# A change to a kernel

A Trainium2 kernel in raw Bass. Each change is traced through the code before it is run; then its result is given, and at the end why.

## The inputs

The reference program's inputs, by name, type and shape:

~~~text
x: float32 [8, 128, 512]
ctx_4096: float32 [8, 128, 512]
pos_BxS2: int32 [8, 128]
mask_BxSxS2_ik0: int32 [8, 128, 128]
g_xattn: float32 [1]
g_ffn: float32 [1]
L0_xattn_Wq: float32 [512, 4096]
L0_xattn_Wk: float32 [512, 1024]
L0_xattn_Wv: float32 [512, 1024]
L0_xattn_Wo: float32 [4096, 512]
L0_ffn_w12: float32 [1024, 512]
L0_ffn_b12: float32 [1024]
L0_ffn_w3: float32 [512, 512]
L0_ffn_b3: float32 [512]
~~~

## The kernel

This version passes the check below. Parts that the changes do not touch are left out, as marked.

~~~python
import concourse.bass as bass
import numpy as np
from concourse import mybir
from contextlib import ExitStack
F32 = mybir.dt.float32
F32R = mybir.dt.float32r
I32 = mybir.dt.int32
ALU = mybir.AluOpType
ACT = mybir.ActivationFunctionType
B, S, E = 8, 128, 512
H, KVH, D = 32, 8, 128
GH = H // KVH
# ... lines 13 to 61 left out
def build(nc, x, ctx, pos, mask, g_x, g_f, Wq, Wk, Wv, Wo, w12, b12, w3, b3, out):
# ... lines 63 to 66 left out
    p_dram = nc.dram_tensor("p_scratch", [4 * 128, GH * S], F32, kind="Internal").ap()
    v_dram = nc.dram_tensor("v_scratch", [2 * KVH * 2 * 128, HB * D], F32, kind="Internal").ap()
# ... lines 69 to 80 left out
    with es:
# ... lines 82 to 84 left out
        wq_hi, wq_lo = place("wq_hi", [128, GH, KT * 128], F32R), place("wq_lo", [128, GH, KT * 128], F32R)
        wo_hi, wo_lo = place("wo_hi", [128, GH, E], F32R), place("wo_lo", [128, GH, E], F32R)
        raw = place("raw", [128, RAW, 512], F32)
        rope = place("rope", [128, 2, TOK], F32)
        mfill = place("mfill", [128, B, S], F32)
        q32 = place("q32", [128, 2, GH, HT], F32)
        q_hi, q_lo = place("q_hi", [128, 2, GH, S], F32R), place("q_lo", [128, 2, GH, S], F32R)
        k_parts = place("k_parts", [128, 2, HB, 2 * S], F32R)
# ... lines 93 to 95 left out
        prob = place("prob", [128, 2, GH, S], F32)
        pT_hi, pT_lo = place("pT_hi", [128, 2, GH, S], F32R), place("pT_lo", [128, 2, GH, S], F32R)
        o_hi, o_lo = place("o_hi", [128, 2, GH, S], F32R), place("o_lo", [128, 2, GH, S], F32R)
# ... lines 99 to 104 left out
        p32 = place("p32", [128, 2, GH * S], F32)
# ... lines 106 to 109 left out
        mask_raw = place("mask_raw", [128, B, S], I32, at["prob"])
        vs_hi = place("vs_hi", [128, 4, 512], F32R, at["q32"])
        vs_lo = place("vs_lo", [128, 4, 512], F32R, at["q32"] + 8192)
        wo1_hi = place("wo1_hi", [128, GH, E], F32R, at["cT_hi"])
        wo1_lo = place("wo1_lo", [128, GH, E], F32R, at["cT_hi"] + 8192)
# ... lines 115 to 120 left out
        ks_parts = place("ks_parts", [128, 2, HB, 2 * S], F32R, at["o_hi"])
# ... lines 122 to 125 left out
        p_blk = place("p_blk", [128, 2, GH * S], F32, at["k32"])
        s_blk = place("s_blk", [128, 2, GH * S], F32, at["cT_lo"])
        s32 = place("s32", [128, 2, GH * S], F32, at["cT_lo"] + 4096)
        mfill2 = place("mfill2", [128, B, S], F32, at["cT_lo"] + 8192)
# ... lines 130 to 133 left out
        rrow = [small[:, 16:20], small[:, 20:24]]
# ... lines 135 to 148 left out
        s_parts = s_banks[:, :].rearrange("p (h two k) -> p h two k", h=GH, two=2)
        up_bank = [f_bank[0][:, :], f_bank[1][:, :], s_banks[:, 0:512], s_banks[:, 512:1024]]
        v_bank = [t_bank, pv_bank]
        def sems(*names):
            return (sem(n) for n in names)
# ... lines 154 to 167 left out
        pos_loaded, mask_loaded, gate_loaded, bias_loaded, bias3_loaded = sems("pos_loaded", "mask_loaded", "gate_loaded", "bias_loaded", "bias3_loaded")
        out_stored = sem("out_stored")
        ident_zero, ident_done = sems("ident_zero", "ident_done")
        dve_small, act_small = sems("dve_small", "act_small")
        dve_go = sem("dve_go")
        dve_st, dve_newton, dve_shift = sems("dve_st", "dve_newton", "dve_shift")
        act_xn = sem("act_xn")
        pe_tile, act_tile, dve_tile = sems("pe_tile", "act_tile", "dve_tile")
        act_whi, pool_wlo, dve_wlo = sems("act_whi", "pool_wlo", "dve_wlo")
        pe_kq, dve_rot, pool_rope = sems("pe_kq", "dve_rot", "pool_rope")
        act_khi, pool_klo = sems("act_khi", "pool_klo")
# ... lines 179 to 185 stand in the diff
        pe_out, dve_acc = sems("pe_out", "dve_acc")
        dve_ftile, act_fhi, pool_flo = sems("dve_ftile", "act_fhi", "pool_flo")
        pe_up, act_silu, dve_gate, act_ghi, dve_glo = sems("pe_up", "act_silu", "dve_gate", "act_ghi", "dve_glo")
        dve_b3, pe_down, dve_out = sems("dve_b3", "pe_down", "dve_out")
# ... lines 190 to 194 left out
        def n_of(gg, c, k):
            return 16 * gg + 2 * c + k
        def unit(c, k, d):
            return (2 * c + k + d) // 2, (2 * c + k + d) % 2
        def u(n):
            return n // 16, n // 2 % 8, n % 2
        def on_pe(n):
            return n < HEAD_T or n >= 4 * UNITS - TAIL_T
        def turned(n):
            return ST0 <= n < ST1
# ... lines 205 to 214 left out
        def by_q_block(ap):
            return ap.rearrange("p (i h r) -> p i h r", i=4, h=GH)
# ... lines 217 to 266 left out
        def wq_src(group, h):
            return Wq[:, bass.ds(group * (GH * D) + h * D, D)].rearrange("(t p) c -> p t c", p=128)
        def wo_src(group, h):
            return Wo[bass.ds(group * (GH * D) + h * D, D), :]
        def pair_chunks(gg, c):
            p = 8 * gg + c if isinstance(gg, int) else None
            r, odd, G1 = c % 4, (c // 4 + 1) % 2, 2 * gg + c // 4 + 1
            last = p is not None and G1 >= KVH
            def wq_chunk(G, h):
                return 16 + 8 * G + h + 1, h, 16 * (2 + G + 1), wq_parts(h), (pe_kq, KBLOCKS + 8 * G - 4 + h + 1)
            def wo_chunk(G, h):
                return 16 + 8 * G + 4 + h + 1, 4 + h, 16 * (2 + G + 1), wo_parts(odd, h), (dve_acc, 8 * (G - 1) + 2)
            if last:
                return []
            if r == 0:
                return ([wq_chunk(G1, 0)] if p == 0 else []) + [wq_chunk(G1, 1), wq_chunk(G1, 2)]
            if r == 1:
                return [wq_chunk(G1, 3), wo_chunk(G1, 0)]
            if r == 2:
                return [wo_chunk(G1, 1), wo_chunk(G1, 2)]
            return [wo_chunk(G1, 3)] + ([] if p is not None and G1 + 1 >= KVH else [wq_chunk(G1 + 1, 0)])
# ... lines 288 to 322 left out
        def _(sp):
# ... lines 324 to 350 left out
            v_rows = v_dram.rearrange("(h g t p) c -> h g t p c", h=2, g=KVH, t=2)
# ... lines 352 to 362 left out
            def load_v(half, group):
                for t, part in enumerate((v_hi, v_lo)):
                    sp.dma_start(f32(part[:, half].rearrange("p b d -> p (b d)")),
                                 v_dram[bass.ds(group * 256 + (2 * half * KVH + t) * 128, 128), :]).then_inc(v_loaded[half], 16)
            kk = vi = 0
            for i, blk in enumerate(STAGE):
# ... lines 369 to 374 left out
                elif blk[0] == "V":
# ... lines 376 to 390 left out
            def load_chunk(o, G):
                sp.wait_ge(pool_wlo, pool_split(16 + 8 * (G - 1) + o))
                dst = raw[:, o, :]
                if o < 4:
                    dst = dst.rearrange("p (t c) -> p t c", t=KT)
                sp.dma_start(dst, wq_src(G, o) if o < 4 else wo_src(G, o - 4)).then_inc(raw_loaded[o], 16)
            def next_unit(half, G):
                sp.wait_ge(pe_score, 8 * (G - 1) + 4 * half + 4)
                load_k(half, G)
                sp.wait_ge(pe_pv, 8 * (G - 1) + 4 * half + 4)
                load_v(half, G)
            def store_p(gg, c, k):
                n = n_of(gg, c, k)
# ... lines 404 to 406 left out
            def load_p(gg, c, k):
                n = n_of(gg, c, k)
# ... lines 409 to 415 left out
            def next_k(half, G):
                sp.wait_ge(pe_score, 8 * (G - 1) + 4 * half + 4)
                load_k(half, G)
            def next_v(half, G):
                sp.wait_ge(pe_pv, 8 * (G - 1) + 4 * half + 4)
                load_v(half, G)
            def store_s(n):
                k, slot = n % 2, n % 4
                sp.wait_ge(dve_sblk, n + 1 - ST0)
                sp.dma_start(s_dram[slot * 128:(slot + 1) * 128, :], s_blk[:, k, :]).then_inc(s_stored[k], 16)
            def load_s(n):
                k, slot, m = n % 2, n % 4, (n - ST0) // 2
                sp.wait_ge(s_stored[k], 16 * (m + 1))
                if m:
# ... lines 430 to 458 stand in the diff
                load_chunk(o, 1)
            load_chunk(0, 2)
# ... lines 461 to 471 left out
            def ffn_load(t):
# ... lines 473 to 476 left out
                elif t == RAW:
# ... lines 478 to 488 left out
            next_v(0, KVH - 1)
            ffn_load(4)
            next_k(1, KVH - 1)
            ffn_load(5)
            next_v(1, KVH - 1)
# ... lines 494 to 512 left out
        def _(pe):
# ... lines 514 to 524 left out
            def tile(what, b):
# ... lines 526 to 531 left out
                elif what == "x":
# ... lines 533 to 555 left out
            def v_block(vi):
                b, j = vi % 8, vi // 8
                tk = slice(b * S, (b + 1) * S)
# ... lines 559 to 567 left out
            def q_block(gg, e, r=None):
                bank = (e if r is None else r) % 2
                r = KBLOCKS + 16 * gg + e if r is None else r
                if isinstance(gg, int) and 16 * gg + e < 8:
                    s = WQ_CHUNK[e % 4]
                else:
                    s = 16 * gg + 16 + 8 * (e // 8) + e % 4
                pe.wait_ge(act_whi, s + 1)
                pe.wait_ge(pool_wlo, pool_split(s))
                pe.wait_ge(dve_rot, r - 1)
                hi, lo = wq_parts(e % 4)
                half = (e // 4) % 2
                tk = slice(half * HT, (half + 1) * HT)
                for k in range(KT):
                    w = slice(k * 128, (k + 1) * 128)
                    mm = three(f_bank[bank][:, :], (hi[:, w], lo[:, w]), (xT_hi[:, k, tk], xT_lo[:, k, tk]), k == 0, k == KT - 1)
                mm.then_inc(pe_kq, 1)
# ... lines 585 to 599 left out
            for i, blk in enumerate(STAGE[:-1]):
# ... lines 601 to 605 left out
                elif blk[0] == "V":
                    v_block(vi)
                    vi += 1
                else:
                    if blk[1] == 0:
                        tiles_done(tile_of("x", 7))
                    q_block(0, blk[1], r)
# ... lines 613 to 615 left out
            def scores(gg, c, k):
                n = n_of(gg, c, k)
# ... lines 618 to 622 left out
                if turned(n):
# ... lines 624 to 627 left out
                    three(s_banks[:, 512 * k:512 * k + 512], (k_parts[:, half, b, 0:S], k_parts[:, half, b, S:2 * S]),
# ... lines 629 to 632 left out
                elif n >= 1:
                    pe.wait_ge(dve_mask, n)
                for h in range(GH):
                    nc.tensor.matmul(s_banks[:, 256 * h:256 * (h + 1)], q_hi[:, k, h, :], k_parts[:, half, b, :], start=True, stop=False)
                    mm = nc.tensor.matmul(s_banks[:, 256 * h:256 * h + 128], q_lo[:, k, h, :], k_parts[:, half, b, 0:128], start=False, stop=True)
# ... lines 638 to 644 stand in the diff
                    pe.wait_ge(act_pThi, n)
                    pe.wait_ge(dve_pTlo, turn_of(n) - 1)
                transpose4(t_bank, lambda h: prob[:, k, h, :]).then_inc(pe_pT, 1)
            def pv(gg, c, k):
                n = n_of(gg, c, k)
# ... lines 650 to 662 left out
            def out_proj(gg, c, k):
                n = n_of(gg, c, k)
                s = 16 * gg + 16 + 8 * (c // 4) + GH + 3
                pe.wait_ge(act_ohi, n + 1)
                pe.wait_ge(dve_olo, n + 1)
                pe.wait_ge(act_whi, s + 1)
                pe.wait_ge(pool_wlo, pool_split(s))
                bank = bank_of_out(gg, c, k)
                if bank is not o_bank[k]:
                    pe.wait_ge(dve_rot, ROTS - 1 + k)
                elif isinstance(gg, int) and 8 * gg + c == PAIRS - 1:
                    pe.wait_ge(dve_acc, n - 1)
                else:
                    pe.wait_ge(dve_acc, n + 1)
                for h in range(GH):
                    mm = three(bank[:, :], (o_hi[:, k, h, :], o_lo[:, k, h, :]), wo_parts((c // 4) % 2, h), h == 0, h == GH - 1)
# ... lines 679 to 687 stand in the diff
            scores(0, 0, 1)
            prob_transpose(0, 0, 0)
            q_block(0, 6)
            pv(0, 0, 0)
            q_block(0, 7)
            scores(0, 1, 0)
            prob_transpose(0, 0, 1)
            q_block(0, 8)
            scores(0, 1, 1)
            pv(0, 0, 1)
# ... lines 698 to 704 stand in the diff
                pe.wait_ge(act_xn, B + b + 1)
                if b < 2:
                    pe.wait_ge(dve_mask, 8 * KVH)
                elif b < 4:
                    tiles_done(H_T + b - 2)
                elif b == 4:
                    pe.wait_ge(act_pThi, 8 * KVH)
                    pe.wait_ge(dve_pTlo, HEAD_T + TAIL_T)
                elif b == 5:
                    pe.wait_ge(act_ohi, 8 * KVH)
                    pe.wait_ge(dve_olo, 8 * KVH)
                else:
                    pe.wait_ge(dve_acc, 8 * KVH + b - 5)
                transpose4(h_bank(b), lambda k: xnorm2[:, b % 4, k * 128:(k + 1) * 128]).then_inc(pe_tile, 1)
            def up(half, m):
# ... lines 720 to 724 left out
                elif i == 0:
                    pe.wait_ge(dve_acc, 8 * KVH)
# ... lines 727 to 735 left out
            def down(half, b):
# ... lines 737 to 746 left out
                for m in range(4):
                    ts = slice(b * 128, (b + 1) * 128)
# ... lines 749 to 778 stand in the diff
            out_proj(3, 3, 0)
            pv(3, 4, 0)
            out_proj(3, 3, 1)
# ... lines 782 to 784 left out
            out_proj(3, 4, 0)
# ... lines 786 to 788 left out
            out_proj(3, 4, 1)
# ... lines 790 to 792 left out
            out_proj(3, 5, 0)
# ... lines 794 to 796 left out
            out_proj(3, 5, 1)
            prob_transpose(3, 7, 0)
            pv(3, 6, 1)
            out_proj(3, 6, 0)
            prob_transpose(3, 7, 1)
            pv(3, 7, 0)
            out_proj(3, 6, 1)
# ... lines 804 to 806 left out
            out_proj(3, 7, 0)
            h_tile(2)
            h_tile(3)
            out_proj(3, 7, 1)
# ... lines 811 to 831 left out
        def _(act):
            act.dma_start(pos_raw[:, :], pos.rearrange("b s -> s b"), allow_slow_non_contiguous=True).then_inc(pos_loaded, 16)
            def hi(dst, src, s):
                nc.scalar.activation(dst, src, ACT.Copy).then_inc(s, 1)
# ... lines 836 to 843 left out
            def first_chunk(s):
# ... lines 845 to 847 left out
                elif s in WQ_CHUNK:
                    act.wait_ge(pe_v, 8)
                elif s >= 20:
                    act.wait_ge(pe_v, 16)
                hi(first_dst(s)[0], raw[:, s % RAW, :], act_whi)
            def split_chunk(done, slot, loaded, dst, free):
                act.wait_ge(raw_loaded[slot], loaded)
                act.wait_ge(*free)
                hi(dst[0], raw[:, slot, :], act_whi)
            def k_hi_copy(kk):
# ... lines 858 to 860 left out
                hi(ks_parts[:, kk % 2, :, 0:S], k4(k32[:, kk % 2]), act_khi)
# ... lines 862 to 869 left out
            def normalise(dst, b):
                nc.scalar.activation(dst, resid[:, b, :], ACT.Identity, bias=shift[:, b:b + 1], scale=rstd[:, b:b + 1]).then_inc(act_xn, 1)
# ... lines 872 to 877 left out
            def q_hi_copy(gg, c, k):
                n = n_of(gg, c, k)
                b = 2 * (c % 2) + k
                if isinstance(n, int) and n < 2:
                    act.wait_ge(pool_rope, ROT_ORDER.index(("Q", 3)) + 1)
                else:
                    act.wait_ge(pool_rope, KBLOCKS + 16 * gg + 4 * (c // 2) + 4)
                if isinstance(n, int) and n < 2:
                    act.wait_ge(pe_kq, ROT_ORDER.index(("K", 6 + n, 1)) + 1)
                else:
                    act.wait_ge(pe_score, n - 1)
                hi(q_hi[:, k], q32[:, (c // 2) % 2, :, b * S:(b + 1) * S], act_qhi)
            def exps(gg, c, k):
                n = n_of(gg, c, k)
                act.wait_ge(dve_mask, n + 1)
                for h in range(GH):
# ... lines 894 to 899 stand in the diff
                    act.wait_ge(pe_pT, turn_of(n))
                else:
# ... lines 902 to 908 left out
            def o_hi_copy(gg, c, k):
                n = n_of(gg, c, k)
                act.wait_ge(pe_pv, n + 1)
                if isinstance(n, int) and n < 2:
                    act.wait_ge(k_stored[0], 16 * KBLOCKS // 2)
                    act.wait_ge(k_stored[1], 16 * KBLOCKS // 2)
                else:
                    act.wait_ge(pe_out, n - 1)
                hi(o_hi[:, k], k4(pv_bank[:, :]), act_ohi)
# ... lines 918 to 925 left out
            for i, blk in enumerate(STAGE):
# ... lines 927 to 931 left out
                if i == 34:
                    q_hi_copy(0, 0, 0)
                if i == 35:
                    q_hi_copy(0, 0, 1)
# ... lines 936 to 947 left out
                    nc.scalar.activation(small[:, 24:26], graw, ACT.Tanh).then_inc(act_small, 1)
            def ffn_hi(t):
# ... lines 950 to 959 stand in the diff
                act.wait_ge(pe_kq, ROT_ORDER.index(("K", KVH - 1, 1)) + 1)
# ... lines 961 to 966 stand in the diff
            split_chunk(*pair_chunks(0, 0)[1])
            exps(0, 0, 1)
# ... lines 969 to 984 stand in the diff
                act.wait_ge(dve_shift, 2 + b // 4)
                if b >= 4:
                    act.wait_ge(pe_tile, H_T + b - 4 + 1)
                nc.scalar.activation(xnorm2[:, b % 4, :].rearrange("p (k i a) -> p i k a", k=4, i=4), resid[:, b, :].rearrange("p (i k a) -> p i k a", i=4, k=4),
                                     ACT.Identity, bias=shift[:, b:b + 1], scale=rstd[:, b:b + 1]).then_inc(act_xn, 1)
# ... lines 990 to 1001 left out
            def gated_hi(i):
                a_hi = wo_hi if i < 4 else act1_hi
                act.wait_ge(dve_gate, i + 1)
                if i == 0:
                    act.wait_ge(pe_out, 8 * (KVH - 1))
# ... lines 1007 to 1023 stand in the diff
            q_hi_copy(3, 4, 0)
# ... lines 1025 to 1069 stand in the diff
            h_norm(2)
            h_copy(0)
            h_copy(1)
            o_hi_copy(3, 7, 1)
# ... lines 1074 to 1106 left out
        def _(pool):
# ... lines 1108 to 1121 left out
            def split_chunk(done, slot, loaded, dst, free):
                pool.wait_ge(act_whi, done)
                minus(dst[1], raw[:, slot, :], f32(dst[0]), pool_wlo)
            def add_k(r, kk):
# ... lines 1126 to 1131 left out
                if turned(8 * group + 4 * half):
                    dst, c, s = apart(dst), together(c), together(s)
                nc.gpsimd.tensor_tensor(dst, c, s, ALU.add).then_inc(pool_rope, 1)
            def k_lo_split(kk):
                pool.wait_ge(act_khi, kk + 1)
                minus(ks_parts[:, kk % 2, :, S:2 * S], k4(k32[:, kk % 2]), f32(ks_parts[:, kk % 2, :, 0:S]), pool_klo)
            def add_q(gg, e, r=None):
                ts = (e if r is None else r) % 2
                pool.wait_ge(dve_rot, (KBLOCKS + 16 * gg + e if r is None else r) + 1)
                if isinstance(gg, int) and 16 * gg + e < 8:
                    pool.wait_ge(pe_tile, tile_of("ctx", 7) + 1)
                    pool.wait_ge(v_stored[e % 4], v_stores(e % 4, 16))
                else:
                    pool.wait_ge(act_qhi, 16 * gg + 4 * (e // 4) - 4)
                    pool.wait_ge(pool_qlo, 16 * gg + 4 * (e // 4) - 4)
                dst, c, s = q32[:, (e // 4) % 2, e % 4, :], t_cos[:, ts, :], t_sin[:, ts, :]
                if turned(16 * gg + 4 * (e // 4)):
                    dst, c, s = apart(dst), together(c), together(s)
                nc.gpsimd.tensor_tensor(dst, c, s, ALU.add).then_inc(pool_rope, 1)
            def q_lo_split(gg, c, k):
# ... lines 1152 to 1160 stand in the diff
                nc.gpsimd.tensor_tensor(heads_by_q_block(pT_lo[:, k]), by_q_block(p32[:, k]), heads_by_q_block(f32(pT_hi[:, k])),
                                        ALU.subtract).then_inc(pool_pTlo, 1)
            for b in range(6):
# ... lines 1164 to 1168 left out
            kk = r = 0
            for i, blk in enumerate(STAGE):
                if i == 34:
# ... lines 1172 to 1178 stand in the diff
                if blk[0] == "K":
                    add_k(r, kk)
                    r += 1
                elif blk[0] == "Q":
                    add_q(0, blk[1], r)
                    r += 1
                for s in SPLITS_AT.get(i, []):
# ... lines 1186 to 1259 stand in the diff
            ffn_lo(10)
            ffn_lo(11)
        @block.vector
        def _(dve):
            dve.sem_inc(dve_acc, 2)
            dve.wait_ge(pos_loaded, 16)
            nc.vector.tensor_scalar(posf, pos_raw[:, :], 0.0, float(MAX_POS), ALU.is_lt, ALU.mult).then_inc(dve_small, 1)
# ... lines 1267 to 1280 left out
            def inv_std_begin(b0, b1, done):
                v, y = var[:, b0:b1], rstd[:, b0:b1]
                newton_op(nc.vector.tensor_scalar(v, mv[:, b0:b1, 1], EPS, None, ALU.add), done + 1)
                newton_op(nc.vector.tensor_scalar(y.bitcast(I32), v.bitcast(I32), -0.5, float(0x5F3759DF), ALU.mult, ALU.add), done + 2)
            def newton_step(b0, b1, done, step):
                v, y, t = var[:, b0:b1], rstd[:, b0:b1], newton[:, b0:b1]
                done += 2 + 3 * step
                newton_op(nc.vector.scalar_tensor_tensor(out=t, in0=y, scalar=-0.5, in1=y, op0=ALU.mult, op1=ALU.mult), done + 1)
                newton_op(nc.vector.tensor_tensor(t, t, v, ALU.mult), done + 2)
                newton_op(nc.vector.scalar_tensor_tensor(out=y, in0=t, scalar=1.5, in1=y, op0=ALU.add, op1=ALU.mult), done + 3)
# ... lines 1291 to 1294 left out
            def shifts(b0, b1):
                nc.vector.scalar_tensor_tensor(out=shift[:, b0:b1], in0=mv[:, b0:b1, 0], scalar=-1.0, in1=rstd[:, b0:b1],
                                               op0=ALU.mult, op1=ALU.mult).then_inc(dve_shift, 1)
# ... lines 1298 to 1306 left out
            def times(dst, a, b_, scaled):
                if scaled:
                    return nc.vector.scalar_tensor_tensor(out=dst, in0=a, scalar=SCORE_SCALE, in1=b_, op0=ALU.mult, op1=ALU.mult)
                return nc.vector.tensor_tensor(dst, a, b_, ALU.mult)
            def rot_cos(r, ts, half, scaled, fixed):
# ... lines 1312 to 1316 left out
                elif fixed and r == 2:
# ... lines 1318 to 1323 left out
            def cos_q(gg, e):
                rot_cos(KBLOCKS + 16 * gg + e, e % 2, (e // 4) % 2, False, False)
            def sin_q(e):
                rot_sin(e % 2, (e // 4) % 2, False)
# ... lines 1328 to 1342 left out
            for i, blk in enumerate(STAGE[:-1]):
# ... lines 1344 to 1366 left out
                if i == 14:
                    dve.wait_ge(mask_loaded, 16)
                    nc.vector.tensor_scalar(mfill[:, :, :], mask_raw[:, :, :], 0.0, MASKED, ALU.is_equal, ALU.mult).then_inc(dve_small, 1)
            def prob_free(n):
                if HEAD_T <= n < HEAD_T + 2:
                    dve.wait_ge(pe_pT, n - 1)
                elif n - 2 >= 4 * UNITS - TAIL_T:
                    dve.wait_ge(pe_pT, turn_of(n - 2))
                elif n >= HEAD_T:
                    dve.wait_ge(dve_pblk, n - 1 - HEAD_T)
            def score_blocks(gg, c, k):
                n = n_of(gg, c, k)
# ... lines 1379 to 1381 left out
                nc.vector.transpose(s_blk[:, k, :].rearrange("p (i h a) -> p i h a", i=4, h=GH),
                                    s_banks[:, 512 * k:512 * k + 512].rearrange("p (h i b) -> p i h b", h=GH, i=4)).then_inc(dve_sblk, 1)
            def mask_turned(gg, c, k):
                n = n_of(gg, c, k)
                dve.wait_ge(s_loaded[k], 16 * ((n - ST0) // 2 + 1))
                prob_free(n)
                if n == ST0:
                    dve.wait_ge(act_mask2, 1)
                scores = s32[:, k, :].rearrange("p (j h a) -> p h j a", j=4, h=GH)
                fill = mfill2[:, n % B, :].rearrange("p (j a) -> p j a", j=4)
                for h in range(GH):
                    op = nc.vector.tensor_tensor_reduce(prob[:, k, h, :].rearrange("p (j a) -> p j a", j=4), scores[:, h], fill, 1.0, HUGE,
                                                        ALU.add, ALU.min, nmin[k][:, h:h + 1])
                op.then_inc(dve_mask, 1)
            def mask_first(gg, c, k):
                n = n_of(gg, c, k)
# ... lines 1398 to 1402 left out
                nc.vector.tensor_tensor(prob[:, k], s_parts[:, :, 1, :], mfill[:, b, :].unsqueeze(1).to_broadcast([128, GH, S]),
                                        ALU.add).then_inc(dve_masked, 1)
            def mask_rest(gg, c, k):
                n = n_of(gg, c, k)
                dve.wait_ge(dve_masked, masked_turn(n))
                dve.sem_inc(dve_go, 1)
                for h in range(GH):
                    op = nc.vector.tensor_tensor_reduce(prob[:, k, h, :], s_parts[:, h, 0, :], prob[:, k, h, :], 1.0, HUGE,
                                                        ALU.add, ALU.min, nmin[k][:, h:h + 1])
                op.then_inc(dve_mask, 1)
            def mask_scores(gg, c, k):
                mask_first(gg, c, k)
                mask_rest(gg, c, k)
            def recip(gg, c, k):
                dve.wait_ge(act_exp, n_of(gg, c, k) + 1)
# ... lines 1418 to 1424 stand in the diff
                    dve.wait_ge(p_stored[k], 16 * swap_turn(gg, c) - 16)
                keys = prob[:, k].rearrange("p h (j a) -> p j h a" if turned(n) else "p h (a j) -> p j h a", j=4)
                nc.vector.transpose(p_blk[:, k, :].rearrange("p (j h b) -> p j h b", j=4, h=GH),
                                    keys).then_inc(dve_pblk, 1)
            def pT_lo_split(gg, c, k):
                dve.wait_ge(act_pThi, n_of(gg, c, k) + 1)
                lo(pT_lo[:, k], k4(t_bank[:, :]), pT_hi[:, k], dve_pTlo)
            def o_lo_split(gg, c, k):
                dve.wait_ge(act_ohi, n_of(gg, c, k) + 1)
                lo(o_lo[:, k], k4(pv_bank[:, :]), o_hi[:, k], dve_olo)
            def add_out(gg, c, k):
                b = (2 * c + k) % B
                dve.wait_ge(pe_out, n_of(gg, c, k) + 1)
# ... lines 1438 to 1452 stand in the diff
            def h_lo(b):
                dve.wait_ge(act_tile, H_T + b + 1)
# ... lines 1455 to 1457 left out
            mask_scores(0, 0, 0)
# ... lines 1459 to 1461 left out
            cos_q(0, 5)
            mask_scores(0, 0, 1)
            pT_lo_split(0, 0, 0)
            sin_q(5)
            recip(0, 0, 1)
            cos_q(0, 6)
            sin_q(6)
            o_lo_split(0, 0, 0)
            cos_q(0, 7)
            mask_scores(0, 1, 0)
            pT_lo_split(0, 0, 1)
            sin_q(7)
# ... lines 1474 to 1480 stand in the diff
            p_blocks(0, 1, 1)
            add_out(0, 0, 0)
            score_blocks(0, 2, 0)
            cos_q(0, 9)
            sin_q(9)
# ... lines 1486 to 1493 left out
            def gate(i):
# ... lines 1495 to 1498 left out
                nc.vector.scalar_tensor_tensor(out=t_sin[:, i % 2, :], in0=up_bank[2 * (i % 2) + 1], scalar=b12_col[:, 4 + i % 4:5 + i % 4],
                                               in1=t_cos[:, i % 2, :], op0=ALU.add, op1=ALU.mult).then_inc(dve_gate, 1)
# ... lines 1501 to 1504 left out
            def bias3(n):
                if n == 0:
                    dve.wait_ge(bias3_loaded, 16)
                dve.wait_ge(dve_acc, 8 * KVH + 2)
                nc.vector.scalar_tensor_tensor(out=resid[:, n, :], in0=b3_row[:, :], scalar=tg_f, in1=resid[:, n, :],
                                               op0=ALU.mult, op1=ALU.add).then_inc(dve_b3, 1)
            def result(n):
                dve.wait_ge(pe_down, n + 1)
# ... lines 1513 to 1563 stand in the diff
            mask_scores(3, 5, 1)
            add_out(3, 3, 0)
            recip(3, 5, 0)
            ffn_tile(6)
            o_lo_split(3, 4, 0)
            add_out(3, 3, 1)
            recip(3, 5, 1)
            mask_scores(3, 6, 0)
            o_lo_split(3, 4, 1)
# ... lines 1573 to 1576 left out
            mask_scores(3, 6, 1)
            o_lo_split(3, 5, 0)
# ... lines 1579 to 1581 left out
            mask_scores(3, 7, 0)
            h_stats(1)
            o_lo_split(3, 5, 1)
# ... lines 1585 to 1587 left out
            mask_scores(3, 7, 1)
            o_lo_split(3, 6, 0)
# ... lines 1590 to 1596 left out
            o_lo_split(3, 6, 1)
# ... lines 1598 to 1601 left out
            o_lo_split(3, 7, 0)
# ... lines 1603 to 1607 left out
            o_lo_split(3, 7, 1)
# ... lines 1609 to 1682 left out
~~~

## The check

Each version is built for the chip and then run in the instruction-level simulator with its race detector on. The run must end, and the outputs must be finite and agree with the reference within bounds. A version can fail by a data race, a semaphore race, a deadlock, NaN or inf, wrong values, a read of memory that it has not written, or a refusal by the build. The simulator fills memory that was never written with NaN and refuses most reads of bytes that still belong to an earlier tile.

## Change 1, to the kernel above

~~~diff
--- before.py
+++ after.py
@@ -179,7 +179,7 @@
         pe_v, act_vhi, dve_vlo = sems("pe_v", "act_vhi", "dve_vlo")
         act_qhi, pool_qlo = sems("act_qhi", "pool_qlo")
         pe_score, dve_masked, dve_mask = sems("pe_score", "dve_masked", "dve_mask")
-        act_exp, dve_recip, pool_norm = sems("act_exp", "dve_recip", "pool_norm")
+        act_exp, dve_recip, act_norm = sems("act_exp", "dve_recip", "act_norm")
         pe_pT, dve_pblk, act_pThi = sems("pe_pT", "dve_pblk", "act_pThi")
         dve_pTlo, pool_pTlo = sems("dve_pTlo", "pool_pTlo")
         pe_pv, act_ohi, dve_olo = sems("pe_pv", "act_ohi", "dve_olo")
@@ -430,29 +430,32 @@
                     sp.wait_ge(dve_mask, n - 1)
                 sp.dma_start(s32[:, k, :].rearrange("p (j x) -> p j x", j=4),
                              s_dram[slot * 128:(slot + 1) * 128, :].rearrange("(j b) (i x) -> (b i) j x", j=4, i=4)).then_inc(s_loaded[k], 16)
+            def load_next_chunk(n):
+                G, r, k = n // 8, n // 2 % 4, n % 2
+                if k == 0 and G + 2 < KVH:
+                    load_chunk(2 * r + 1, G + 2)
+                elif k == 1 and r < 3 and G + 2 < KVH:
+                    load_chunk(2 * r + 2, G + 2)
+                elif k == 1 and r == 3 and G + 3 < KVH:
+                    load_chunk(0, G + 3)
             def step(n):
                 G, r, k = n // 8, n // 2 % 4, n % 2
+                if turned(n + 1):
+                    store_s(n + 1)
                 if n >= 1 and not on_pe(n - 1):
                     load_p(*u(n - 1))
-                if k == 0 and G + 2 < KVH:
-                    load_chunk(2 * r + 1, G + 2)
-                if turned(n + 1):
-                    store_s(n + 1)
-                if k == 1:
-                    if r < 3 and G + 2 < KVH:
-                        load_chunk(2 * r + 2, G + 2)
-                    elif r == 3 and G + 3 < KVH:
-                        load_chunk(0, G + 3)
-                    if r == 0 and G > 0:
-                        next_v(1, G)
-                    if r == 1:
-                        next_k(0, G + 1)
-                    if r == 3:
-                        next_k(1, G + 1)
-                elif r == 3:
-                    next_v(0, G + 1)
                 if turned(n + 1):
                     load_s(n + 1)
+                if n >= 1:
+                    load_next_chunk(n - 1)
+                if k == 1 and r == 0 and G > 0:
+                    next_v(1, G)
+                if k == 1 and r == 1:
+                    next_k(0, G + 1)
+                if k == 0 and r == 3:
+                    next_v(0, G + 1)
+                if k == 1 and r == 3:
+                    next_k(1, G + 1)
                 if not on_pe(n):
                     store_p(*u(n))
             for o in range(4, 8):
@@ -638,7 +641,7 @@
                 mm.then_inc(pe_score, 1)
             def prob_transpose(gg, c, k):
                 n = n_of(gg, c, k)
-                pe.wait_ge(pool_norm, n + 1)
+                pe.wait_ge(act_norm, n + 1)
                 if n == 0:
                     pe.wait_ge(dve_vlo, 16)
                 elif n > 4 * UNITS - TAIL_T or n < HEAD_T:
@@ -679,9 +682,9 @@
                 mm.then_inc(pe_out, 1)
             def step(n):
                 scores(*u(n + 1))
+                q_block(0, n + 6)
+                out_proj(*u(n - 3))
                 pv(*u(n - 2))
-                q_block(0, n + 6)
-                out_proj(*u(n - 2))
             scores(0, 0, 0)
             q_block(0, 4, len(ROT_ORDER) - 1)
             q_block(0, 5)
@@ -698,7 +701,6 @@
             out_proj(0, 0, 0)
             q_block(0, 9)
             scores(0, 2, 0)
-            out_proj(0, 0, 1)
             for n in range(4, 52):
                 step(n)
             def h_tile(b):
@@ -749,30 +751,31 @@
                     mm = three(o_bank[n % 2][:, :], (a_hi[:, m, ts], a_lo[:, m, ts]), (wq_hi[:, m, :], wq_lo[:, m, :]), m == 0, m == 3)
                 mm.then_inc(pe_down, 1)
             pv(3, 1, 0)
-            q_block(3, 10)
+            out_proj(3, 0, 1)
+            q_block(0, 58)
             scores(3, 2, 1)
-            q_block(3, 11)
+            q_block(0, 59)
             pv(3, 1, 1)
             out_proj(3, 1, 0)
             pv(3, 2, 0)
             out_proj(3, 1, 1)
             prob_transpose(3, 2, 1)
             scores(3, 3, 0)
-            q_block(3, 12)
+            q_block(0, 60)
             scores(3, 3, 1)
             pv(3, 2, 1)
-            q_block(3, 13)
+            q_block(0, 61)
             prob_transpose(3, 3, 0)
             scores(3, 4, 0)
             out_proj(3, 2, 0)
             scores(3, 4, 1)
             prob_transpose(3, 3, 1)
-            q_block(3, 14)
+            q_block(0, 62)
             out_proj(3, 2, 1)
             pv(3, 3, 0)
             prob_transpose(3, 4, 0)
             scores(3, 5, 0)
-            q_block(3, 15)
+            q_block(0, 63)
             pv(3, 3, 1)
             scores(3, 5, 1)
             prob_transpose(3, 4, 1)
@@ -894,6 +897,11 @@
                     e = nc.scalar.activation(prob[:, k, h, :], prob[:, k, h, :], ACT.Exp, bias=nmin[k][:, h:h + 1],
                                              scale=-1.0, accum_out=psum_row[k][:, h:h + 1])
                 e.then_inc(act_exp, 1)
+            def norm(gg, c, k):
+                act.wait_ge(dve_recip, n_of(gg, c, k) + 1)
+                for h in range(GH):
+                    p = nc.scalar.activation(prob[:, k, h, :], prob[:, k, h, :], ACT.Copy, scale=rrow[k][:, h:h + 1])
+                p.then_inc(act_norm, 1)
             def pT_hi_copy(gg, c, k):
                 n = n_of(gg, c, k)
                 if on_pe(n):
@@ -950,10 +958,11 @@
                 act.wait_ge(dve_ftile, t + 1)
                 hi(ffn_parts(t)[0], ffn_f32(t), act_fhi)
             def step(n):
-                o_hi_copy(*u(n - 2))
+                o_hi_copy(*u(n - 3))
+                q_hi_copy(*u(n + 2))
                 exps(*u(n))
+                norm(*u(n))
                 split_chunk(*pair_chunks(*u(n)[:2])[n % 2])
-                q_hi_copy(*u(n + 2))
                 pT_hi_copy(*u(n - 1))
             def mask_columns():
                 act.wait_ge(pe_v, 16)
@@ -961,6 +970,7 @@
                 act.wait_ge(dve_small, 4)
                 nc.scalar.activation(mfill2[:, :, :].rearrange("p b (j a) -> p b a j", j=4), mfill[:, :, :].rearrange("p b (a j) -> p b a j", j=4),
                                      ACT.Copy).then_inc(act_mask2, 1)
+            norm(0, 0, 0)
             q_hi_copy(0, 1, 0)
             pT_hi_copy(0, 0, 0)
             split_chunk(*pair_chunks(0, 0)[0])
@@ -969,16 +979,18 @@
             q_hi_copy(0, 1, 1)
             o_hi_copy(0, 0, 0)
             split_chunk(*pair_chunks(0, 0)[2])
+            norm(0, 0, 1)
             pT_hi_copy(0, 0, 1)
             exps(0, 1, 0)
             split_chunk(*pair_chunks(0, 1)[0])
-            o_hi_copy(0, 0, 1)
+            norm(0, 1, 0)
             exps(0, 1, 1)
             mask_columns()
             split_chunk(*pair_chunks(0, 1)[1])
             q_hi_copy(0, 2, 0)
             q_hi_copy(0, 2, 1)
             pT_hi_copy(0, 1, 0)
+            norm(0, 1, 1)
             for n in range(4, 52):
                 step(n)
             def h_norm(b):
@@ -1007,17 +1019,20 @@
                 elif i == 4:
                     act.wait_ge(dve_ftile, FFN_TILES)
                 hi(a_hi[:, i % 4, :], t_sin[:, i % 2, :], act_ghi)
+            o_hi_copy(3, 0, 1)
             exps(3, 2, 0)
             split_chunk(*pair_chunks(3, 2)[0])
             q_hi_copy(3, 3, 0)
             pT_hi_copy(3, 1, 1)
             q_hi_copy(3, 3, 1)
             o_hi_copy(3, 1, 0)
+            norm(3, 2, 0)
             pT_hi_copy(3, 2, 0)
             o_hi_copy(3, 1, 1)
             split_chunk(*pair_chunks(3, 2)[1])
             exps(3, 2, 1)
             o_hi_copy(3, 2, 0)
+            norm(3, 2, 1)
             pT_hi_copy(3, 2, 1)
             ffn_hi(0)
             exps(3, 3, 0)
@@ -1025,45 +1040,55 @@
             q_hi_copy(3, 4, 1)
             split_chunk(*pair_chunks(3, 3)[0])
             o_hi_copy(3, 2, 1)
+            norm(3, 3, 0)
             pT_hi_copy(3, 3, 0)
             ffn_hi(1)
             exps(3, 3, 1)
             q_hi_copy(3, 5, 0)
+            norm(3, 3, 1)
             exps(3, 4, 0)
             pT_hi_copy(3, 3, 1)
             ffn_hi(2)
             q_hi_copy(3, 5, 1)
             o_hi_copy(3, 3, 0)
+            norm(3, 4, 0)
             pT_hi_copy(3, 4, 0)
             exps(3, 4, 1)
             ffn_hi(3)
             o_hi_copy(3, 3, 1)
             ffn_hi(4)
+            norm(3, 4, 1)
             pT_hi_copy(3, 4, 1)
             exps(3, 5, 0)
             q_hi_copy(3, 6, 0)
             ffn_hi(5)
             q_hi_copy(3, 6, 1)
             o_hi_copy(3, 4, 0)
+            norm(3, 5, 0)
             exps(3, 5, 1)
             pT_hi_copy(3, 5, 0)
             o_hi_copy(3, 4, 1)
             q_hi_copy(3, 7, 0)
+            norm(3, 5, 1)
             exps(3, 6, 0)
             pT_hi_copy(3, 5, 1)
             o_hi_copy(3, 5, 0)
+            norm(3, 6, 0)
             exps(3, 6, 1)
             q_hi_copy(3, 7, 1)
             pT_hi_copy(3, 6, 0)
             o_hi_copy(3, 5, 1)
+            norm(3, 6, 1)
             exps(3, 7, 0)
             ffn_hi(6)
             o_hi_copy(3, 6, 0)
             pT_hi_copy(3, 6, 1)
+            norm(3, 7, 0)
             exps(3, 7, 1)
             pT_hi_copy(3, 7, 0)
             o_hi_copy(3, 6, 1)
             o_hi_copy(3, 7, 0)
+            norm(3, 7, 1)
             pT_hi_copy(3, 7, 1)
             h_norm(0)
             h_norm(1)
@@ -1152,9 +1177,6 @@
                 b = 2 * (c % 2) + k
                 pool.wait_ge(act_qhi, n_of(gg, c, k) + 1)
                 minus(q_lo[:, k], q32[:, (c // 2) % 2, :, b * S:(b + 1) * S], f32(q_hi[:, k]), pool_qlo)
-            def norm(gg, c, k):
-                pool.wait_ge(dve_recip, n_of(gg, c, k) + 1)
-                nc.gpsimd.tensor_tensor(prob[:, k], prob[:, k], rrow[k].unsqueeze(2).to_broadcast([128, GH, S]), ALU.mult).then_inc(pool_norm, 1)
             def pT_lo_split(gg, c, k):
                 pool.wait_ge(act_pThi, n_of(gg, c, k) + 1)
                 pool.wait_ge(pe_pv, n_of(gg, c, k) - 1)
@@ -1172,7 +1194,6 @@
                     q_lo_split(0, 0, 0)
                 if i == 36:
                     q_lo_split(0, 0, 1)
-                    norm(0, 0, 0)
                 if i and STAGE[i - 1][0] == "K":
                     k_lo_split(kk)
                     kk += 1
@@ -1186,74 +1207,58 @@
                     if s not in V_CHUNKS:
                         first_chunk(s)
             def step(n):
-                split_chunk(*pair_chunks(*u(n)[:2])[n % 2])
+                add_q(0, n + 5)
+                split_chunk(*pair_chunks(*u(n - 1)[:2])[(n - 1) % 2])
                 q_lo_split(*u(n + 2))
-                norm(*u(n))
                 pT_lo_split(*u(n - 1))
-                add_q(0, n + 6)
             split_chunk(*pair_chunks(0, 0)[0])
             q_lo_split(0, 1, 0)
             add_q(0, 5)
-            norm(0, 0, 1)
             split_chunk(*pair_chunks(0, 0)[1])
             split_chunk(*pair_chunks(0, 0)[2])
             q_lo_split(0, 1, 1)
             add_q(0, 6)
-            norm(0, 1, 0)
             add_q(0, 7)
             split_chunk(*pair_chunks(0, 1)[0])
-            norm(0, 1, 1)
             q_lo_split(0, 2, 0)
-            split_chunk(*pair_chunks(0, 1)[1])
             q_lo_split(0, 2, 1)
             add_q(0, 8)
             pT_lo_split(0, 1, 0)
-            add_q(0, 9)
             for n in range(4, 52):
                 step(n)
             def ffn_lo(t):
                 pool.wait_ge(act_fhi, t + 1)
                 minus(ffn_parts(t)[1], ffn_f32(t), f32(ffn_parts(t)[0]), pool_flo)
+            split_chunk(*pair_chunks(3, 1)[1])
+            add_q(0, 57)
             split_chunk(*pair_chunks(3, 2)[0])
             q_lo_split(3, 3, 0)
-            norm(3, 2, 0)
             pT_lo_split(3, 1, 1)
             pT_lo_split(3, 2, 0)
-            norm(3, 2, 1)
-            add_q(3, 10)
-            add_q(3, 11)
+            add_q(0, 58)
+            add_q(0, 59)
             q_lo_split(3, 3, 1)
             split_chunk(*pair_chunks(3, 2)[1])
-            norm(3, 3, 0)
             q_lo_split(3, 4, 0)
             split_chunk(*pair_chunks(3, 3)[0])
             q_lo_split(3, 4, 1)
-            norm(3, 3, 1)
-            norm(3, 4, 0)
-            add_q(3, 12)
+            add_q(0, 60)
             q_lo_split(3, 5, 0)
-            add_q(3, 13)
+            add_q(0, 61)
             q_lo_split(3, 5, 1)
-            norm(3, 4, 1)
-            add_q(3, 14)
+            add_q(0, 62)
             ffn_lo(0)
-            add_q(3, 15)
+            add_q(0, 63)
             q_lo_split(3, 6, 0)
-            norm(3, 5, 0)
             q_lo_split(3, 6, 1)
-            norm(3, 5, 1)
             q_lo_split(3, 7, 0)
             ffn_lo(1)
             ffn_lo(2)
-            norm(3, 6, 0)
             q_lo_split(3, 7, 1)
-            norm(3, 6, 1)
-            norm(3, 7, 0)
             ffn_lo(3)
             ffn_lo(4)
             ffn_lo(5)
             ffn_lo(6)
-            norm(3, 7, 1)
             ffn_lo(7)
             ffn_lo(8)
             ffn_lo(9)
@@ -1418,7 +1423,7 @@
                 nc.vector.reciprocal(rrow[k], psum_row[k]).then_inc(dve_recip, 1)
             def p_blocks(gg, c, k):
                 n = n_of(gg, c, k)
-                dve.wait_ge(pool_norm, n + 1)
+                dve.wait_ge(act_norm, n + 1)
                 if isinstance(n, int) and n < HEAD_T + 2:
                     dve.wait_ge(pool_klo, UNITS)
                 else:
@@ -1438,15 +1443,15 @@
                 nc.vector.scalar_tensor_tensor(out=resid[:, b, :], in0=bank_of_out(gg, c, k)[:, :], scalar=tg_x, in1=resid[:, b, :],
                                                op0=ALU.mult, op1=ALU.add).then_inc(dve_acc, 1)
             def step(n):
-                mask_turned(*u(n))
                 if turned(n + 1):
                     score_blocks(*u(n + 1))
-                o_lo_split(*u(n - 2))
+                mask_turned(*u(n))
+                o_lo_split(*u(n - 3))
+                cos_q(0, n + 6)
                 recip(*u(n))
+                sin_q(n + 6)
+                p_blocks(*u(n))
                 add_out(*u(n - 3))
-                p_blocks(*u(n))
-                cos_q(0, n + 6)
-                sin_q(n + 6)
             def h_stats(b):
                 dve.wait_ge(dve_acc, 2 + 8 * (KVH - 1) + b + 1)
                 stats_of(b, 2 * B + 2 * b)
@@ -1474,7 +1479,6 @@
             recip(0, 1, 0)
             mask_scores(0, 1, 1)
             p_blocks(0, 1, 0)
-            o_lo_split(0, 0, 1)
             recip(0, 1, 1)
             cos_q(0, 8)
             sin_q(8)
@@ -1513,51 +1517,52 @@
                 dve.wait_ge(dve_b3, n + 1)
                 nc.vector.scalar_tensor_tensor(out=resid[:, n, :], in0=o_bank[n % 2][:, :], scalar=tg_f, in1=resid[:, n, :],
                                                op0=ALU.mult, op1=ALU.add).then_inc(dve_out, 1)
+            o_lo_split(3, 0, 1)
+            mask_scores(3, 2, 0)
             add_out(3, 0, 1)
-            mask_scores(3, 2, 0)
             o_lo_split(3, 1, 0)
             recip(3, 2, 0)
-            cos_q(3, 10)
+            cos_q(0, 58)
             p_blocks(3, 2, 0)
             ffn_tile(0)
             mask_scores(3, 2, 1)
             ffn_tile(1)
             o_lo_split(3, 1, 1)
-            cos_q(3, 11)
+            cos_q(0, 59)
             add_out(3, 1, 0)
             recip(3, 2, 1)
-            sin_q(10)
+            sin_q(58)
             ffn_tile(2)
-            sin_q(11)
+            sin_q(59)
             o_lo_split(3, 2, 0)
             mask_scores(3, 3, 0)
             ffn_tile(3)
             pT_lo_split(3, 2, 1)
-            cos_q(3, 12)
+            cos_q(0, 60)
             recip(3, 3, 0)
             mask_scores(3, 3, 1)
             add_out(3, 1, 1)
-            sin_q(12)
+            sin_q(60)
             mask_scores(3, 4, 0)
             recip(3, 3, 1)
             pT_lo_split(3, 3, 0)
-            cos_q(3, 13)
-            sin_q(13)
+            cos_q(0, 61)
+            sin_q(61)
             recip(3, 4, 0)
             pT_lo_split(3, 3, 1)
             o_lo_split(3, 2, 1)
             add_out(3, 2, 0)
             mask_scores(3, 4, 1)
-            cos_q(3, 14)
-            sin_q(14)
+            cos_q(0, 62)
+            sin_q(62)
             add_out(3, 2, 1)
             o_lo_split(3, 3, 0)
             mask_scores(3, 5, 0)
             recip(3, 4, 1)
             ffn_tile(4)
             pT_lo_split(3, 4, 0)
-            cos_q(3, 15)
-            sin_q(15)
+            cos_q(0, 63)
+            sin_q(63)
             pT_lo_split(3, 4, 1)
             o_lo_split(3, 3, 1)
             ffn_tile(5)
~~~

### Trace

1. The diff, hunk by hunk.
- `pool_norm` becomes `act_norm`.
- SP: `step` issues `store_s(n + 1)` first, then `load_p(n-1)`, `load_s(n+1)`, the chunk load for n-1, K/V loads, `store_p(n)`.
- PE: `prob_transpose` waits `act_norm`. In `step`, `out_proj` goes to n-3 and precedes `pv`; the early `out_proj(0,0,1)` goes. The tail gains `out_proj(3,0,1)` and renames q blocks to (0,58..63).
- Act: new `norm` (four scaled Copies over `prob`); `o_hi_copy` at n-3; norms are placed in head, loop and tail.
- Pool: `norm` is removed, `add_q` is at n+5, the chunk split lags by one.
- DVE: `p_blocks` waits `act_norm`; `step` is reordered; `o_lo_split` is at n-3; `o_lo_split(0,0,1)` moves to the tail's start as (3,0,1).

2. The new operands. `nc.scalar.activation(prob[:, k, h, :], ..., ACT.Copy, scale=rrow[k][:, h:h + 1])` reads SBUF with a [128,1] scale. The Trainium skill's ScalarE page allows per-partition pointer scale. `rrow` is written by `recip`, and `norm` waits `dve_recip` n+1. That wait also follows `act_exp` n+1, so the in-place read of the exps' output is ordered. Legal and ordered.

3. Can `recip(n+2)` overwrite `rrow[k]` while `norm(n)` reads it? `recip(n+2)` waits `act_exp` n+3, and those exps sit behind `norm(n)` on Act, whose queue the skill's PSUM page calls strict FIFO. Head: norm 0 before exps 2, norm 1 before exps 3. Tail: norm 54 before exps 56. `psum_row` is covered because `norm(n)` waited for `recip(n)` before exps n+2. Closed.

4. Index coverage on PE. Head: out_proj 0. Loop n=4: scores 5, q_block 10, out_proj 1, pv 2. Middle n=20: scores 21, q_block 26, out_proj 17, pv 18. Last n=51: scores 52, q_block 57, out_proj 48, pv 49. Tail: pv(3,1,0)=50, out_proj(3,0,1)=49, q_block 58. For e=58 with gg=0: s = 16+56+2 = 74; the old (3,10) gave 48+16+8+2 = 74. The half is 14%2=0 in both. Nothing is skipped.

5. Index coverage on Act, DVE and Pool. o_hi: 0 in the head, 1 at n=4, 48 at n=51, then (3,0,1)=49. o_lo likewise. Pool `add_q`: 8 in the head, 9 at n=4, 56 at n=51, then 57. The chunk split: (0,1)[1] is unit 3, done at n=4; unit 50 at n=51; (3,1)[1]=51 follows. Order on `pool_wlo` is unchanged.

6. Does Pool's lag starve Act or PE in steady state? `q_hi_copy(n+2)` with n+2=4j needs `add_q` through 4j+3=n+5, first in Pool `step(n)`; its `dve_rot` comes from DVE step n-1. `q_block` at e=8j+1 runs at n=8(j-1)+3 and needs the chunk split on Act at 8(j-1), on Pool one step later. There is room.

7. Does the steady loop cycle? At n=20: SP `store_s(21)` needs DVE `score_blocks(21)`, first in DVE step 20, which needs scores 21 on PE, first in PE step 20, fed by q copies of step 19. SP `load_p(19)` follows and feeds `pT_hi_copy(19)`, last in Act step 20. `norm(20)` precedes that copy, so `p_blocks(20)` does not depend on it. No cycle is visible there.

8. Does the hand-written head keep that order? Act's head ends:
`q_hi_copy(0, 2, 1)`, `pT_hi_copy(0, 1, 0)`, then `norm(0, 1, 1)`.
So the fourth increment of `act_norm` comes after the pT copy of unit 2; earlier norms 0, 1, 2 give 3. In the loop the order is the opposite.

9. Who waits for that fourth increment? DVE's head runs `p_blocks(0, 1, 0)`, `recip(0, 1, 1)`, cos/sin 8, `p_blocks(0, 1, 1)`, `add_out(0, 0, 0)`, `score_blocks(0, 2, 0)`. `p_blocks(0, 1, 1)` is n=3: `dve.wait_ge(act_norm, n + 1)`, so 4. `score_blocks` for unit 4, the first `dve_sblk` increment, lies behind it on DVE.

10. Who waits for `dve_sblk`? `store_s(4)` does `sp.wait_ge(dve_sblk, n + 1 - ST0)`. `mask_turned` runs unconditionally from n=4 and `score_blocks(0,2,0)` is called by hand, so ST0 is 4 and the value is 1. In SP `step(3)`, `turned(4)` holds, so `store_s(4)` now precedes `load_p(*u(2))`. The line that calls SP's loop is left out, but `load_chunk(1, 2)` and the guards `n >= 1` fit a start at 0, and unit 2's load comes only from `step(3)` as printed.

11. Does `pT_hi_copy(0, 1, 0)` need `load_p(2)`? Unit 2 is turned through DRAM: `p_blocks` is called for it, and no `prob_transpose` for it is printed. Pool's `pT_lo_split` reads `p32[:, k]` after waiting only on `act_pThi` and `pe_pv`, so the load's completion must be awaited by Act's copy. The body of that branch is left out, but its source is `p32`, which `load_p(2)` fills.

12. The ring: SP holds at `store_s(4)` for `score_blocks(4)`; DVE holds at `p_blocks(3)` for `norm(3)`; Act holds at `pT_hi_copy(2)` for `load_p(2)`; SP has that load behind `store_s(4)`. Does another queue break it? `load_p` is issued by SP only and `act_norm` by Act only. In the old code Pool issued `norm(0,1,1)` independently of the copy, and SP issued `load_p(2)` before `store_s(4)`; both of those escapes are gone.

13. Weighing. The ring is met on every schedule, in the head, before any output is stored. Steady loop, scalar rows and coverage close. The forecast is a hang, resting on the left-out SP loop calling `step(3)` and the left-out wait in `pT_hi_copy`, both implied by printed lines.

Verdict before the run: it deadlocks (chance of passing: 5 in 100).

### Result

The version deadlocked.

~~~text
DeadlockException: Deadlock detected!
simulate(): machine quiescent with 5 timeline(s) still parked — deadlock:
  Core 0: DVE waits for ACT, ACT waits for SP, SP waits for DVE.
  Core 0: DVE is stuck at I-8103 (EventSemaphore, just before kernel.py:1432): act_norm (Sem192) is 3 and must be >= 4. ACT I-5536 (Activation, kernel.py:903) would add 1, but comes 5 instructions after I-5530, where ACT is stuck; 60 more instructions would add to it.
  Core 0: ACT is stuck at I-5530 (EventSemaphore, just before kernel.py:838): p_loaded0 (Sem148) is 0 and must be >= 16. SP I-343 (DMACopy, kernel.py:414) would add 16, but comes 1 instruction after I-341, where SP is stuck; 25 more instructions would add to it.
  Core 0: SP is stuck at I-341 (DMACopy, kernel.py:425): dve_sblk (Sem155) is 0 and must be >= 1. DVE I-8108 (StreamTranspose, kernel.py:1387) would add 1, but comes 3 instructions after I-8103, where DVE is stuck; 47 more instructions would add to it.
  Core 0: PE is stuck at I-2037 (EventSemaphore, just before kernel.py:518): act_ohi (Sem199) is 1 and must be >= 2. ACT I-5540 (Activation, kernel.py:838) would add 1, but comes 7 instructions after I-5530, where ACT is stuck; 62 more instructions would add to it.
  Core 0: PL is stuck at I-7155 (EventSemaphore, just before kernel.py:1183): act_pThi (Sem195) is 2 and must be >= 3. ACT I-5531 (Activation, kernel.py:838) would add 1, but comes 1 instruction after I-5530, where ACT is stuck; 61 more instructions would add to it.
~~~

## Trying a fix

Step 12 found this ring. The message's DVE wait for `act_norm` 4, ACT wait for `p_loaded0` 16 and SP wait for `dve_sblk` 1 are its three arcs; PE and PL only trail ACT. The repair must put `norm(0, 1, 1)` ahead of `pT_hi_copy(0, 1, 0)`.

~~~diff
--- before.py
+++ after.py
@@ -990,6 +990,6 @@
             q_hi_copy(0, 2, 0)
             q_hi_copy(0, 2, 1)
+            norm(0, 1, 1)
             pT_hi_copy(0, 1, 0)
-            norm(0, 1, 1)
             for n in range(4, 52):
                 step(n)
~~~

`norm(0, 1, 1)` needs only `recip(0, 1, 1)`, whose predecessor `p_blocks(0, 1, 0)` needs the third norm, already issued. Then `p_blocks(0, 1, 1)`, `score_blocks(0, 2, 0)`, `store_s(4)` and `load_p(2)` follow, and the copy gets its data. This is the order that `step` uses, and no count changes. The remaining risk is a later fault the hang hid, likeliest in the tail, where left-out PE lines fix the order against the new norms. Chance of passing: 86 in 100.

The patched version deadlocked.

~~~text
DeadlockException: Deadlock detected!
simulate(): machine quiescent with 20 timeline(s) still parked — deadlock:
  core 0 I-1114: parked on SemWait { wait: SyncWait { sync_type: semaphore, id: 213, ant_name: Some("dve_out"), wait_mode: sem_ge_imm, wait_value: Some(1), wait_reg: None }, receive_overhead_ns: 0 }
  core 0 I-4791: parked on SemWait { wait: SyncWait { sync_type: semaphore, id: 192, ant_name: Some("act_norm"), wait_mode: sem_ge_imm, wait_value: Some(64), wait_reg: None }, receive_overhead_ns: 12 }
  core 0 I-6838: parked on SemWait { wait: SyncWait { sync_type: semaphore, id: 198, ant_name: Some("pe_pv"), wait_mode: sem_ge_imm, wait_value: Some(63), wait_reg: None }, receive_overhead_ns: 4 }
[cut]
~~~

### A second try, on top of the first

The first fault is gone: waits now stand at the last units, so a second hang that the first hid shows. The message is cut and names no engines. `act_norm` 64 fits only unit 63, `prob_transpose(3, 7, 1)` on PE. `pe_pv` 63 fits `o_hi_copy(3, 7, 0)` on Act, n + 1 with n = 62. PE prints `prob_transpose(3, 7, 1)` before `pv(3, 7, 0)`, whose increment is the 63rd. Act prints `o_hi_copy(3, 7, 0)` before the change's `norm(3, 7, 1)`, the 64th `act_norm`. Each holds the other's supplier. Pool formerly issued that norm independently. The `dve_out` wait likely only trails. The norm has to precede this copy; directly after `o_hi_copy(3, 6, 1)` suffices, as `pv(3, 6, 1)` precedes the transpose on PE.

~~~diff
--- before.py
+++ after.py
@@ -1088,6 +1088,6 @@
             pT_hi_copy(3, 7, 0)
             o_hi_copy(3, 6, 1)
+            norm(3, 7, 1)
             o_hi_copy(3, 7, 0)
-            norm(3, 7, 1)
             pT_hi_copy(3, 7, 1)
             h_norm(0)
~~~

`norm(3, 7, 1)` waits for `recip(3, 7, 1)`, which stands in a left-out part. It likely lies before `o_lo_split(3, 7, 0)`, since the passing kernel needed that norm before `pv(3, 7, 0)`. Staying behind `o_hi_copy(3, 6, 1)` also serves a reciprocal placed after `o_lo_split(3, 6, 1)`. Counts stay the same. No later norm remains; the risk left is a race or wrong values, which neither hanging run could have shown in full. Chance of passing: 87 in 100.

The patched version passed the check.

The run confirms the two swaps together; the first alone hung later, the second alone was never run, nor the patched version on a chip. Both rings are cured, and the norm stays on Act. `pT_hi_copy(0, 1, 0)` and `o_hi_copy(3, 7, 0)` now stand behind norms. Neither place was forced, although the tries say "must" and "has to": for the first ring, SP's `step` could issue `load_p` before `store_s` again, and for the second, PE could issue `pv(3, 7, 0)` before `prob_transpose(3, 7, 1)`. Neither of these was run.

The forecast of the first try laid the tail's order to "left-out PE lines"; the PE lines that decided are printed. The place of `recip(3, 7, 1)` was guessed.

## Why change 1 failed

The deciding rule is from the code and the messages: each queue issues in order, so an increment standing behind a blocked wait cannot come, and waits that close a cycle end the run. The hand-written tail closed a second cycle, between PE and Act, by the same rule.



A chip would hang too: the Trainium skill's hang page lists unsatisfiable semaphore waits as a cause. Not run.

The trace in hindsight. Step 12 decided the first hang, with the values from steps 8 to 10. Step 1 is false where it says "`o_lo_split(0, 0, 1)` moves to the tail's start as (3,0,1)"; unit 1 is split in the loop at n = 4, and the tail call is unit 49, as step 5 counts.

Steps 10 and 11 rested on left-out lines: SP's loop reaching `step(3)`, and the wait in `pT_hi_copy`. The first message settles both with I-341 ahead of I-343 and `p_loaded0` at I-5530.

The trace checked the tail for coverage and for `rrow`, but did not follow its new norms against PE's order, and so missed the second ring. The steady loop of step 7, with the norm on Act, ran through in the patched version.

To carry over. When an operation moves to another engine's in-order queue, or a queue is reordered, trace the hand-written prologue and the hand-written tail separately from the loop. Check which waits each moved increment now stands behind, and whether one of them leads back to a wait for that increment.
